# A change to a kernel

A Trainium2 kernel in raw Bass for eight cores. Each change is traced through the code before it is run; then its result is given, and at the end why.

## The inputs

From the reference program:

~~~python
kernel_name = 'mk_prb_d1_jaxref_1024_89fc54'
def setup_inputs(seed: int = 0):
    np.random.seed(seed)
    _w = jnp.asarray
    def _L0_attn_setup():
        import jax, jax.numpy as jnp
        import numpy as np
        W_SEG = 2048
        R = 4
        OFFSET = 0
        H = 16
        C = 1024
        M = W_SEG // R
        def _mha(xi, w_in, b_in, w_out, b_out):
            b, s, m, c = xi.shape
            dh = c // H
            qkv = jnp.einsum('bsmc,ec->bsme', xi, w_in) + b_in
            q, k, v = jnp.split(qkv, 3, axis=-1)
            q = q.reshape(b, s, m, H, dh)
            k = k.reshape(b, s, m, H, dh)
            v = v.reshape(b, s, m, H, dh)
            scores = jnp.einsum('bsqhd,bskhd->bshqk', q, k) / jnp.sqrt(jnp.asarray(dh, xi.dtype))
            causal = jnp.tril(jnp.ones((m, m), dtype=bool))
            scores = jnp.where(causal, scores, jnp.asarray(-1000000000.0, xi.dtype))
            p = jax.nn.softmax(scores, axis=-1)
            o = jnp.einsum('bshqk,bskhd->bsqhd', p, v).reshape(b, s, m, c)
            return jnp.einsum('bsmc,oc->bsmo', o, w_out) + b_out
        key = jax.random.key(seed)
        k1, k2, k3, k4, k5 = jax.random.split(key, 5)
        x = jax.random.normal(k1, (4, 8192, C), dtype=jnp.float32)
        w_in = jax.random.normal(k2, (3 * C, C), dtype=jnp.float32) * C ** (-0.5)
        b_in = jnp.zeros((3 * C,), dtype=jnp.float32)
        w_out = jax.random.normal(k3, (C, C), dtype=jnp.float32) * C ** (-0.5)
        b_out = jnp.zeros((C,), dtype=jnp.float32)
        return {'x': x, 'w_in': w_in, 'b_in': b_in, 'w_out': w_out, 'b_out': b_out}
    _L0_attn_in = _L0_attn_setup()
    def _L0_ffn_setup():
        import jax, jax.numpy as jnp
        import numpy as np
        B, T, C = (4, 8192, 1024)
        E, I, IS, K = (8, 128, 256, 6)
        key = jax.random.key(seed)
        ks = jax.random.split(key, 8)
        s = 0.02
        return {'x': jax.random.normal(ks[0], (B, T, C), dtype=jnp.float32), 'w1': jax.random.normal(ks[1], (E, C, I), dtype=jnp.float32) * s, 'w2': jax.random.normal(ks[2], (E, C, I), dtype=jnp.float32) * s, 'w3': jax.random.normal(ks[3], (E, I, C), dtype=jnp.float32) * s, 'ws1': jax.random.normal(ks[4], (C, IS), dtype=jnp.float32) * s, 'ws2': jax.random.normal(ks[5], (C, IS), dtype=jnp.float32) * s, 'ws3': jax.random.normal(ks[6], (IS, C), dtype=jnp.float32) * s, 'wr': jax.random.normal(ks[7], (C, E), dtype=jnp.float32) * s}
    _L0_ffn_in = _L0_ffn_setup()
    _d = {
        "L0_attn_x": _L0_attn_in["x"],
        "L0_attn_w_in": _L0_attn_in["w_in"],
        "L0_attn_b_in": _L0_attn_in["b_in"],
        "L0_attn_w_out": _L0_attn_in["w_out"],
        "L0_attn_b_out": _L0_attn_in["b_out"],
        "L0_ffn_w1": _L0_ffn_in["w1"],
        "L0_ffn_w2": _L0_ffn_in["w2"],
        "L0_ffn_w3": _L0_ffn_in["w3"],
        "L0_ffn_ws1": _L0_ffn_in["ws1"],
        "L0_ffn_ws2": _L0_ffn_in["ws2"],
        "L0_ffn_ws3": _L0_ffn_in["ws3"],
        "L0_ffn_wr": _L0_ffn_in["wr"],
    }
    _x0 = _d["L0_attn_x"]
    _d["L0_attn_x"] = jax.random.normal(jax.random.fold_in(jax.random.key(seed), 1), (4, 8192, 1024), dtype=_x0.dtype)
    del _x0
    return _d
~~~

## The kernel

This version passes the check below. Parts that the changes do not touch are left out, as marked.

~~~python
import contextlib
import numpy as np
import concourse.bass as bass
import concourse.mybir as mybir
from concourse.bass_utils import run_bass_kernel_spmd
F32 = mybir.dt.float32
BF16 = mybir.dt.bfloat16
AF = mybir.ActivationFunctionType
ALU = mybir.AluOpType
AX = mybir.AxisListType.X
f32 = np.float32
P = 128
C = 1024
CI = 8
E = 8
NQ = 4
NB = 10
EPS = f32(1e-5)
NEG = -1.0e9
TINY = 2.0e-38
GROUPS = ((0, 1), (0, 2), (0, 3), (0, 0), (1, 1), (1, 2), (1, 3), (1, 0))
NTILE = 32
ATT0 = (12, 28)
UNITS = ("s0", "s1", 0, 1, 2, 3)
NRES = 3
NPB = 6
NWQK = 2
BATCH = [(n,) for n in range(8)] + [(n, n + 1) for n in range(8, 16, 2)] + [(n,) for n in range(16, NTILE)]
BATCH_OF = {n: k for k, b in enumerate(BATCH) for n in b}
def shared_steps(g):
    for n in range(4 * g, 4 * g + 4):
        yield ("gu", n, "s0")
    yield ("rank", g)
    for n in range(4 * g, 4 * g + 4):
        yield ("gu", n, "s1")
        if n == 4 * g:
            yield ("gate", g)
def attention_steps(seg, fill):
    yield ("q", seg, 0)
    yield ("k", seg, 0)
    for kc in range(NQ):
        yield ("v", seg, 0, kc)
    for hp in range(8):
        yield ("score", seg, hp, 0)
        if hp < 7:
            yield ("q", seg, hp + 1)
        yield ("pnorm", seg, hp, 0)
        yield ("score", seg, hp, 1)
        if hp < 7:
            yield ("k", seg, hp + 1)
        yield ("pnorm", seg, hp, 1)
        yield ("score", seg, hp, 2)
        if 2 <= hp <= 5:
            yield ("v", seg, 1, hp - 2)
        yield ("down", fill + hp, 0)
        yield ("pnorm", seg, hp, 2)
        yield ("score", seg, hp, 3)
        yield ("down", fill + hp, 1)
        if hp >= 1:
            yield ("av", seg, hp - 1)
        yield ("pnorm", seg, hp, 3)
        if seg == 0 and hp % 2 == 1:
            yield ("wo", hp // 2)
def first_steps():
    early = {3: [(0, "s0"), (1, "s0")], 4: [(2, "s0"), (3, "s0")], 5: [(0, "s1")], 6: [(1, "s1")]}
    for n in range(8):
        yield ("ln_stat", n)
        yield ("ln_sd", n)
        if n > 0:
            yield ("xt", n - 1)
        yield ("ln_norm", n)
        for piece in early.get(n - 1, ()):
            yield ("gu_mm", *piece)
    yield ("xt", 7)
    for n in range(4):
        yield ("gu_out", n, "s0")
    yield ("gu_out", 0, "s1")
    yield ("gu_out", 1, "s1")
    yield ("rank", 0)
    yield ("gu", 2, "s1")
    yield ("gu", 3, "s1")
    yield ("gate", 0)
    for n in range(4, 8):
        yield ("gu", n, "s0")
        if n < 7:
            yield ("ht", n - 4, "s1")
    yield ("rank", 1)
    units = [("gu", n, "s1") for n in range(4, 8)]
    units += [("gu", n, u) for u in (0, 1) for n in range(8)]
    units += [("gu", n, "s0") for n in range(8, 12)] + [("gu", n, "s1") for n in range(8, 12)]
    units += [("gu", n, u) for u in (0, 1) for n in range(8, 12)]
    units += [("gu", n, u) for u in (2, 3) for n in range(12)]
    after = {
        0: [("ht", 3, "s1"), ("gate", 1)],
        9: [("ln_stat", BATCH_OF[8])], 11: [("ln_sd", BATCH_OF[8])], 12: [("ln_norm", BATCH_OF[8]), ("ln_stat", BATCH_OF[10])],
        14: [("xt", 8), ("ln_sd", BATCH_OF[10])], 15: [("xt", 9), ("ln_norm", BATCH_OF[10])],
        18: [("xt", 10)], 19: [("xt", 11)],
        23: [("rank", 2)], 24: [("gate", 2)],
        37: [("ln_stat", BATCH_OF[12])], 39: [("ln_sd", BATCH_OF[12])], 40: [("ln_norm", BATCH_OF[12])],
        43: [("xt", 12)], 44: [("xt", 13), ("ln_stat", BATCH_OF[14])], 46: [("ln_sd", BATCH_OF[14])],
        47: [("ln_norm", BATCH_OF[14])], 50: [("xt", 14)], 51: [("xt", 15)],
    }
    waiting = []
    for m, (_, n, u) in enumerate(units):
        yield ("gu", n, u)
        if waiting and waiting[0][0] <= m - 4:
            yield ("ht", *waiting.pop(0)[1])
        if by_pe(n, u):
            waiting.append((m, (n, u)))
        yield from after.get(m, ())
def steps():
    yield from first_steps()
    for n in range(4):
        if n < 2:
            yield ("ln_stat", BATCH_OF[16 + n])
        yield ("down", n, 0)
        yield ("down", n, 1)
        if n < 2:
            yield ("ln_sd", BATCH_OF[16 + n])
            yield ("ln_norm", BATCH_OF[16 + n])
    yield from attention_steps(0, 4)
    for g in range(3, 7):
        yield from shared_steps(g)
        if g == 3:
            yield ("av", 0, 7)
        for n in range(4 * g, 4 * g + 4):
            if g == 3:
                yield ("wo", 4 + n % 4)
            for u in range(4):
                yield ("gu", n, u)
                if n < 26 and u < 3:
                    yield (("ln_stat", "ln_sd", "ln_norm")[u], BATCH_OF[n + 6])
            if g in (4, 5):
                yield ("down", n - 4, 0)
                yield ("down", n - 4, 1)
            if n == 21:
                yield ("wv", 2)
    yield from attention_steps(1, 20)
    yield from shared_steps(7)
    yield ("av", 1, 7)
    for n in range(28, 32):
        for u in range(4):
            yield ("gu", n, u)
    for n in range(28, 32):
        yield ("down", n, 0)
        yield ("down", n, 1)
def by_pe(n, u):
    return n < 12 and u in ("s1", 0, 1)
GU_NO = {}
TR_NO = {}
for _st, *_at in steps():
    if _st in ("gu", "gu_mm"):
        GU_NO[tuple(_at)] = len(GU_NO)
    elif _st in ("xt", "ht"):
        TR_NO[(_st, *_at)] = len(TR_NO)
NHS = 4
NHE = 8
H_AT = {}
for _n, _u in GU_NO:
    if _u == "s1":
        H_AT[(_n, _u)] = ("p" if 4 <= _n < 8 else "s", _n % NHS)
    elif _u != "s0":
        H_AT[(_n, _u)] = ("e", sum(k[0] == "e" for k in H_AT.values()) % NHE)
for _n in range(NTILE):
    H_AT[(_n, "s0")] = H_AT[(_n, "s1")]
H_DONE = {}
_sent = {}
for _n, _u in GU_NO:
    if _u == "s0":
        continue
    if by_pe(_n, _u):
        H_DONE[(_n, _u)] = ("pe", TR_NO[("ht", _n, _u)] + 1)
        continue
    if _n >= 12 and _u in (0, 1, 2):
        continue
    _at = H_AT[(_n, 0 if _n >= 12 and _u == 3 else _u)]
    _sent[_at] = _sent.get(_at, 0) + 1
    H_DONE[(_n, _u)] = ("dma", _at, _sent[_at])
    if _n >= 12 and _u == 3:
        for _k in range(3):
            H_DONE[(_n, _k)] = H_DONE[(_n, 3)]
H_BEFORE = {}
_last = {}
for _n, _u in GU_NO:
    if _u == "s1":
        continue
    _k = (_n, "s1") if _u == "s0" else (_n, _u)
    H_BEFORE[(_n, _u)] = _last.get(H_AT[_k])
    _last[H_AT[_k]] = _k
E_BANK = {}
# ... lines 191 to 197 left out
H_SENT = {}
for _a in ATT0:
    for (_n, _u), (_how, *_done) in H_DONE.items():
        if _n < _a and _how == "dma":
            H_SENT[(_a, _done[0])] = max(_done[1], H_SENT.get((_a, _done[0]), 0))
def p_sent(slot, seg):
    return len(range(slot, 32 * (seg + 1), NPB))
GU_LAST = {n: max(GU_NO[(n, u)] for u in UNITS) for n in range(NTILE)}
def build_nc():
    nc = bass.Bass("TRN2", target_bir_lowering=False)
    dx = nc.dram_tensor("x", [4096, C], F32, kind="ExternalInput").ap()
    dout = nc.dram_tensor("out", [4096, C], F32, kind="ExternalOutput").ap()
    dwqk = nc.dram_tensor("wqk", [8, 2, P, 4, 256], F32, kind="ExternalInput").ap()
    dwv = nc.dram_tensor("wv", [2, 4, P, 2, 512], F32, kind="ExternalInput").ap()
    dwo = nc.dram_tensor("wo", [CI, P, C], F32, kind="ExternalInput").ap()
    dbqk = nc.dram_tensor("bqk", [P, 16], F32, kind="ExternalInput").ap()
    dbv = nc.dram_tensor("bv", [P, 8], F32, kind="ExternalInput").ap()
    dbo = nc.dram_tensor("bo", [1, C], F32, kind="ExternalInput").ap()
    dwgu = nc.dram_tensor("wgu", [4, 4, P, 2, 512], F32, kind="ExternalInput").ap()
    dwsh = nc.dram_tensor("wsh", [4, P, 2, 520], F32, kind="ExternalInput").ap()
    dw3 = nc.dram_tensor("w3", [NB, P, C], F32, kind="ExternalInput").ap()
    xv = dx.rearrange("(s q p r) c -> s r q p c", s=2, q=NQ, p=P, r=4)
    ov = dout.rearrange("(s q p r) c -> s r q p c", s=2, q=NQ, p=P, r=4)
    ctx = contextlib.ExitStack()
    with ctx:
        A = ctx.enter_context
        Wgu = A(nc.sbuf_tensor("Wgu", [P, 4, CI, 512], BF16))
        Wsh = A(nc.sbuf_tensor("Wsh", [P, CI, 520], BF16))
        W3 = A(nc.sbuf_tensor("W3", [P, NB, C], BF16))
        Wo = A(nc.sbuf_tensor("Wo", [P, CI, C], BF16))
        Wqk = A(nc.sbuf_tensor("Wqk", [P, NWQK, CI, 256], BF16))
        Wv = A(nc.sbuf_tensor("Wv", [P, CI, 512], BF16))
        bqk = A(nc.sbuf_tensor("bqk_sb", [P, 16], F32))
        bv = A(nc.sbuf_tensor("bv_sb", [P, 8], F32))
        bo = A(nc.sbuf_tensor("bo_sb", [P, C], F32))
        ident = A(nc.sbuf_tensor("ident", [P, P], BF16))
        cmask = A(nc.sbuf_tensor("cmask", [P, P], BF16))
        tie = A(nc.sbuf_tensor("tie", [P, E, E], F32))
        XF = A(nc.sbuf_tensor("XF", [P, 2, C], F32))
        xn_tm = A(nc.sbuf_tensor("xn_tm", [P, 2, C], BF16))
        XN = A(nc.sbuf_tensor("XN", [P, 8, CI, P], BF16))
        bns = A(nc.sbuf_tensor("bns", [P, 2, 2, 6], F32))
        mv = A(nc.sbuf_tensor("mv", [P, 4, 2], F32))
        sd = A(nc.sbuf_tensor("sd", [P, 4], F32))
        rs = A(nc.sbuf_tensor("rs", [P, 4], F32))
        zc = A(nc.sbuf_tensor("zc", [P, NQ, E], F32))
        zm = A(nc.sbuf_tensor("zm", [P, NQ], F32))
        zy = A(nc.sbuf_tensor("zy", [P, NQ, E], F32))
        zt = A(nc.sbuf_tensor("zt", [P, NQ, E], F32))
        zd = A(nc.sbuf_tensor("zd", [P, NQ, E, E], F32))
        rank = A(nc.sbuf_tensor("rank", [P, NQ, E], F32))
        zq = A(nc.sbuf_tensor("zq", [P, NQ, E], F32))
        zw = A(nc.sbuf_tensor("zw", [P, NQ, E], F32))
        zs = A(nc.sbuf_tensor("zs", [P, NQ], F32))
        gate = A(nc.sbuf_tensor("gate", [P, 16, E], F32))
        sil = A(nc.sbuf_tensor("sil", [P, 4, 256], BF16))
        hss = A(nc.sbuf_tensor("hss", [P, NHS, 256], BF16))
        hse = A(nc.sbuf_tensor("hse", [P, NHE, 256], BF16))
        HT = A(nc.sbuf_tensor("HT", [P, 8, NB, P], BF16))
        res = A(nc.sbuf_tensor("res", [P, NRES, C], F32))
        Qs = A(nc.sbuf_tensor("Qs", [P, 2, 512], BF16))
        Ks = A(nc.sbuf_tensor("Ks", [P, 2, 512], BF16))
        Vs = A(nc.sbuf_tensor("Vs", [P, NQ, C], BF16))
        Pb = A(nc.sbuf_tensor("Pb", [P, 3, NQ, 2, P], BF16))
        PT = A(nc.sbuf_tensor("PT", [P, 2, 12, 256], BF16))
        OFM = A(nc.sbuf_tensor("OFM", [P, CI, 512], BF16))
        nmx = A(nc.sbuf_tensor("nmx", [P, 4, 2], F32))
        zz = A(nc.sbuf_tensor("zz", [P, 4, 2], F32))
        rz = A(nc.sbuf_tensor("rz", [P, 4, 2], F32))
        PS = A(nc.psum_tensor("PS", [P, 8, 512], F32))
        XFalt = Wqk[:, :, :, :].rearrange("p s c k -> p (s c k)").bitcast(F32)
        PTflat = PT[:, :, :, :].rearrange("p s b q -> p (s b q)")
        XFalt2 = Wv[:, :, :].rearrange("p c k -> p (c k)").bitcast(F32)
        def xf(n):
            if 4 <= n < 8:
                return XFalt2[:, C * (n - 4):C * (n - 3)] if n < 6 else res[:, n - 6, :]
            k = n % 4 if n < 16 else n % 2
            return XF[:, k, :] if k < 2 else XFalt[:, C * (k - 2):C * (k - 1)]
        def xn_at(n):
            if 4 <= n < 12:
                return Wo[:, n - 4, :].rearrange("p (c t) -> p c t", c=CI)
            return XN[:, n % 8, :, :]
        def ht_at(n):
            if n < 4:
                return PTflat[:, 1280 * n:1280 * (n + 1)].rearrange("p (b t) -> p b t", b=NB)
            return HT[:, (n - 4) % 8, :, :]
        def h_at(n, u):
            kind, k = H_AT[(n, u)]
            return {"s": hss, "e": hse, "p": Pb[:, 0].rearrange("p c h k -> p c (h k)")}[kind][:, k, :]
        def pb_at(slot):
            if slot < 3:
                return Pb[:, slot]
            h = hss[:, :, :] if slot == 5 else hse[:, 4 * (slot - 3):4 * (slot - 2), :]
            return h.rearrange("p c (h k) -> p c h k", h=2)
        def h_block(u):
            return 8 if u == "s1" else 2 * u
        def ps_bf16(b):
            return PS[:, b, :].bitcast(BF16).rearrange("p (b t) -> p b t", t=P)
        def x_of(n):
            s, r = GROUPS[n // 4]
            return xv[s, r, n % 4]
        def o_of(n):
            s, r = GROUPS[n // 4]
            return ov[s, r, n % 4]
        def sem(name):
            return A(nc.semaphore(name))
        d_x0 = [sem(f"d_x0{i}") for i in range(8)]
        d_x = [sem(f"d_x{i}") for i in range(4)]
        d_xt = [sem(f"d_xt{i}") for i in range(2)]
        d_h = {("s", i): sem(f"d_hs{i}") for i in range(NHS)}
        d_h.update({("e", i): sem(f"d_he{i}") for i in range(NHE)})
# ... lines 309 to 314 left out
        d_w3 = sem("d_w3")
        d_wo = sem("d_wo")
        d_wqk = [sem(f"d_wqk{i}") for i in range(NWQK)]
        d_wv = sem("d_wv")
        g_const = sem("g_const")
        g_bo = sem("g_bo")
        p_gu = sem("p_gu")
        p_dn = sem("p_dn")
        p_q = sem("p_q")
# ... lines 324 to 347 left out
        a_av = sem("a_av")
        a_tr = sem("a_tr")
        def wait_x(eng, n):
            if n < 8:
                eng.wait_ge(d_x0[n], 16)
            elif n < 16:
                eng.wait_ge(d_x[n % 4], 16 * (n // 4 - 1))
            else:
                eng.wait_ge(d_x[n % 2], 16 * (2 + (n - 16) // 2 + 1))
        with nc.Block() as block:
            @block.sync
            def _(sy):
                for n in range(8):
                    sy.dma_start(out=xf(n), in_=x_of(n)).then_inc(d_x0[n], 16)
                for st, *at in steps():
                    if st == "ln_norm":
                        for n in BATCH[at[0]]:
                            if n < 16:
                                continue
                            sy.wait_ge(v_xn, n + 1)
                            sy.wait_ge(p_gu, GU_LAST[n - 16 if n < 20 else n - 8] + 1)
                            sy.dma_start_transpose(out=xn_at(n), in_=xn_tm[:, n % 2, :]).then_inc(d_xt[n % 2], 16)
                    elif st == "gu":
                        n, u = at
# ... lines 372 to 388 left out
                    elif st == "pnorm":
# ... lines 390 to 397 left out
                        nb = 2 * (j + 1)
                        b0 = 0 if j < 2 else 4
                        sy.dma_start_transpose(
                            out=PT[:, n % 2, b0:b0 + nb, 128 * (j % 2):128 * (j % 2) + 128],
# ... lines 402 to 407 left out
            def _(gp):
                gp.dma_start(out=Wsh[:].rearrange("p (a b) k -> p a b k", a=4),
                             in_=dwsh.rearrange("a p b k -> p a b k")).then_inc(d_wsh, 16)
                def load_wgu(u):
                    gp.dma_start(out=Wgu[:, u].rearrange("p (a b) k -> p a b k", a=4),
                                 in_=dwgu[u].rearrange("a p b k -> p a b k")).then_inc(d_wgu[u], 16)
# ... lines 414 to 425 left out
                gp.affine_select(
                    tie[:], tie[:], pattern=[[1, E], [-1, E]], compare_op=ALU.is_ge,
                    fill=TINY, base=-1, channel_multiplier=0).then_inc(g_const, 1)
                def load_wqk(n):
                    if n >= NWQK:
                        gp.wait_ge(p_k, n - NWQK + 1)
                    gp.dma_start(out=Wqk[:, n % NWQK].rearrange("p (a b) k -> p a b k", a=2),
                                 in_=dwqk[n % 8].rearrange("a p b k -> p a b k")).then_inc(d_wqk[n % NWQK], 16)
                def load_wv(i):
                    if i > 0:
                        gp.wait_ge(p_v, 4 * i)
                    gp.dma_start(out=Wv[:].rearrange("p (a b) k -> p a b k", a=4),
                                 in_=dwv[i % 2].rearrange("a p b k -> p a b k")).then_inc(d_wv, 16)
                def load_x(n):
                    gp.dma_start(out=xf(n), in_=x_of(n)).then_inc(d_x[n % 4 if n < 16 else n % 2], 16)
                def load_res(m):
                    if m >= NRES:
                        gp.wait_ge(d_out[m % NRES], 16 * (m // NRES))
                    gp.dma_start(out=res[:, m % NRES, :], in_=x_of(m)).then_inc(d_res[m % NRES], 16)
                gp.wait_ge(d_x0[6], 16)
                load_wgu(0)
                for n in range(8, 12):
                    gp.wait_ge(v_xn, n - 7)
                    load_x(n)
                    if n == 9:
                        load_wgu(1)
                load_wgu(2)
                gp.dma_start(out=bqk[:], in_=dbqk).then_inc(d_bias, 16)
                gp.dma_start(out=bv[:], in_=dbv).then_inc(d_bias, 16)
                gp.dma_start(out=bo[:], in_=dbo.broadcast_to([P, C])).then_inc(d_bias, 16)
                load_wgu(3)
                gp.wait_ge(v_xn, 8)
                for m in range(NRES):
                    load_res(m)
                gp.dma_start(out=W3[:], in_=dw3.rearrange("b p c -> p b c")).then_inc(d_w3, 16)
                for st, *at in steps():
                    if st == "ln_norm":
                        for n in BATCH[at[0]]:
                            k = n + 4 if n < 14 else n + 2
                            if n < 8 or n in (14, 15) or k >= NTILE:
                                continue
                            gp.wait_ge(v_xn, n + 1)
                            load_x(k)
                        if at[0] == BATCH_OF[14]:
                            gp.wait_ge(v_xn, 16)
                            load_wqk(0)
                            load_wv(0)
                            load_wqk(1)
                    elif st == "wo":
                        (k,) = at
                        if k == 0:
                            gp.wait_ge(p_gu, max(GU_LAST[n] for n in range(4, 12)) + 1)
                        gp.dma_start(out=Wo[:, k, :], in_=dwo[k], max_dma_last_dim=2048).then_inc(d_wo, 16)
                    elif st == "wv":
                        load_wv(*at)
                    elif st == "k":
                        seg, hp = at
                        n = 8 * seg + hp
                        if n + NWQK < 16:
                            load_wqk(n + NWQK)
                    elif st == "v":
                        seg, half, kc = at
                        i = 2 * seg + half
                        if kc == 3 and i in (0, 2):
                            load_wv(i + 1)
                    elif st == "down" and at[1] == 1:
                        m = at[0]
                        if m + 1 in range(12, 16) or m + 1 in range(28, 32):
                            k = (m + 1) % NRES
                            gp.wait_ge(d_res[k], 16 * ((m + 1) // NRES + 1))
                            gp.wait_ge(d_bias, 48)
                            gp.tensor_tensor(res[:, k, :], res[:, k, :], bo[:], op=ALU.add).then_inc(g_bo, 1)
                        gp.wait_ge(v_add, 2 * m + 2)
                        gp.dma_start(out=o_of(m), in_=res[:, m % NRES, :]).then_inc(d_out[m % NRES], 16)
                        if 0 < m < NTILE - 2:
                            load_res(m + 2)
            @block.tensor
            def _(t_):
                free = {}
                def bank_wait(*banks):
                    for b in banks:
                        if b in free:
                            t_.wait_ge(*free[b])
                for st, *at in steps():
                    if st in ("gu", "gu_mm"):
                        n, u = at
                        i = GU_NO[(n, u)]
                        b = 2 + i % 6
                        if u == "s0":
                            if n < 16:
                                t_.wait_ge(a_tr, TR_NO[("xt", n)] + 1)
                            else:
                                t_.wait_ge(d_xt[n % 2], 16 * ((n - 16) // 2 + 1))
                            t_.wait_ge(d_wsh, 16)
                            w, k0, nk = Wsh, 0, 264
                        elif u == "s1":
                            w, k0, nk = Wsh, 264, 256
                        else:
                            t_.wait_ge(d_wgu[u], 16)
                            w, k0, nk = Wgu[:, u], 0, 512
                        bank_wait(b)
                        xn = xn_at(n)
                        for ci in range(CI):
                            ins = t_.matmul(PS[:, b, 0:nk], xn[:, ci, :], w[:, ci, k0:k0 + nk],
                                            start=(ci == 0), stop=(ci == CI - 1))
                        ins.then_inc(p_gu, 1)
                        free[b] = (v_h, i + 1)
                    elif st == "xt":
                        (n,) = at
                        i = TR_NO[("xt", n)]
                        b = i % 2
                        if n == 0:
                            t_.wait_ge(g_const, 6)
                        t_.wait_ge(v_xn, n + 1)
                        bank_wait(b)
                        for ci in range(CI):
                            ins = t_.transpose(ps_bf16(b)[:, ci, :], xn_tm[:, n % 2, P * ci:P * (ci + 1)], ident[:])
                        ins.then_inc(p_tr, 1)
                        free[b] = (a_tr, i + 1)
                    elif st == "ht":
                        n, u = at
                        i = TR_NO[("ht", n, u)]
                        b = i % 2
                        t_.wait_ge(v_h, GU_NO[(n, u)] + 1)
# ... lines 550 to 552 left out
                        ins.then_inc(p_tr, 1)
                        free[b] = (a_tr, i + 1)
                    elif st == "down":
                        m, h = at
                        ht = ht_at(m)
                        attended = m - 12 if 12 <= m < 16 else m - 28
                        if h == 0:
                            for how, *done in sorted({H_DONE[(m, u)] for u in UNITS[1:]}, key=str):
                                if how == "pe":
                                    t_.wait_ge(a_tr, done[0])
                                else:
                                    t_.wait_ge(d_h[done[0]], 16 * done[1])
                            if m == 0:
                                t_.wait_ge(d_w3, 16)
                            if m in ATT0:
                                t_.wait_ge(d_wo, 8 * 16)
                                t_.wait_ge(a_av, 8 if m == 12 else 16)
                        cols = slice(512 * h, 512 * (h + 1))
                        bank_wait(h)
                        for k in range(NB):
                            ins = t_.matmul(PS[:, h, :], ht[:, k, :], W3[:, k, cols], start=(k == 0),
                                            stop=(k == NB - 1 and not 0 <= attended < 4))
                        if 0 <= attended < 4:
                            for k in range(CI):
                                ins = t_.matmul(PS[:, h, :], OFM[:, k, 128 * attended:128 * (attended + 1)],
                                                Wo[:, k, cols], start=False, stop=(k == CI - 1))
                        ins.then_inc(p_dn, 1)
                        free[h] = (v_add, 2 * m + h + 1)
                    elif st in ("q", "k"):
                        seg, hp = at
                        n = 8 * seg + hp
                        k = 0 if st == "q" else 1
                        s0 = ATT0[seg] % 8
                        if st == "q" and hp == 0:
                            if seg == 0:
                                t_.wait_ge(a_tr, TR_NO[("xt", 15)] + 1)
                            else:
                                for a in (30, 31):
                                    t_.wait_ge(d_xt[a % 2], 16 * ((a - 16) // 2 + 1))
                        t_.wait_ge(d_wqk[n % NWQK], 16 * (n // NWQK + 1))
                        b = E_BANK[(st, n)]
                        bank_wait(b)
                        for ci in range(CI):
                            ins = t_.matmul(PS[:, b, :], Wqk[:, n % NWQK, ci, 128 * k:128 * (k + 1)],
                                            XN[:, s0:s0 + 4, ci, :], start=(ci == 0), stop=(ci == CI - 1))
                        ins.then_inc((p_q, p_k)[k], 1)
                        free[b] = ((v_q, a_k)[k], n + 1)
                    elif st == "v":
                        seg, half, kc = at
                        i = 8 * seg + 4 * half + kc
                        b = E_BANK[("v", i)]
                        t_.wait_ge(d_wv, 16 * (2 * seg + half + 1))
                        bank_wait(b)
                        for ci in range(CI):
                            ins = t_.matmul(PS[:, b, :], XN[:, ATT0[seg] % 8 + kc, ci, :], Wv[:, ci, :],
                                            start=(ci == 0), stop=(ci == CI - 1))
                        ins.then_inc(p_v, 1)
                        free[b] = (a_v, i + 1)
                    elif st == "score":
                        seg, hp, j = at
                        n = 8 * seg + hp
                        i = 4 * n + j
                        b = 4 + 2 * (i % 2)
                        w = 128 * (j + 1)
                        if j == 0:
                            t_.wait_ge(v_q, n + 1)
                            t_.wait_ge(a_k, n + 1)
                        bank_wait(b, b + 1)
                        for h in range(2):
                            hd = slice(64 * h, 64 * (h + 1))
                            t_.matmul(PS[:, b + h, 0:w], Qs[hd, n % 2, 128 * j:128 * (j + 1)], Ks[hd, n % 2, 0:w],
                                      start=True, stop=False)
                        for h in range(2):
# ... lines 626 to 629 left out
                    elif st == "av":
# ... lines 631 to 633 left out
                        for j in range(4):
                            i = 4 * n + j
                            t_.wait_ge(d_p[i % NPB], 16 * (i // NPB + 1))
                        t_.wait_ge(a_v, 8 * seg + (4 if hp < 4 else 8))
                        bank_wait(b)
                        for half in range(2):
                            nc_ = 2 * (half + 1)
                            for c in range(nc_):
                                q0 = 128 if c == nc_ - 1 else 0
                                for h in range(2):
                                    ins = t_.matmul(
                                        PS[64 * h:64 * (h + 1), b, 256 * half + q0:256 * (half + 1)],
                                        Vs[:, c, 128 * hp + 64 * h:128 * hp + 64 * (h + 1)],
                                        PT[:, n % 2, 4 * half + 2 * c + h, q0:256],
                                        start=(c == 0), stop=(c == nc_ - 1))
                        ins.then_inc(p_av, 1)
                        free[b] = (a_av, n + 1)
            @block.vector
            def _(v):
                for st, *at in steps():
# ... lines 654 to 663 left out
                    elif st == "ln_norm":
# ... lines 665 to 669 left out
                        for n in BATCH[k]:
                            c = n % 4
                            if 2 <= n < 18:
                                v.wait_ge(p_tr, TR_NO[("xt", n - 2)] + 1)
                            elif n >= 18:
                                v.wait_ge(d_xt[n % 2], 16 * ((n - 16) // 2))
                            v.tensor_scalar(
                                out=xn_tm[:, n % 2, :], in0=xf(n), scalar1=mv[:, c, 0:1], scalar2=rs[:, c:c + 1],
                                op0=ALU.subtract, op1=ALU.mult).then_inc(v_xn, 1)
                    elif st == "rank":
# ... lines 680 to 682 left out
                        v.wait_ge(v_zc, 4 * g + 4)
                        v.tensor_reduce(zm[:], zc[:], axis=AX, op=ALU.max).then_inc(v_z, 1)
                        v.tensor_tensor(zd[:], zc[:, :, None, :].broadcast_to([P, NQ, E, E]),
                                        zc[:, :, :, None].broadcast_to([P, NQ, E, E]), op=ALU.subtract).then_inc(v_z, 1)
                        v.wait_ge(v_z, 5 * g + 1)
                        v.tensor_tensor(zy[:], zc[:], zm[:, :, None].broadcast_to([P, NQ, E]),
                                        op=ALU.subtract).then_inc(v_z, 1)
                        v.wait_ge(v_z, 5 * g + 2)
                        v.tensor_tensor(zd[:], zd[:], tie[:, None, :, :].broadcast_to([P, NQ, E, E]),
                                        op=ALU.is_ge).then_inc(v_z, 1)
                        v.wait_ge(v_z, 5 * g + 4)
                        v.tensor_reduce(rank[:], zd[:], axis=AX, op=ALU.add).then_inc(v_z, 1)
                    elif st == "gate":
# ... lines 696 to 711 left out
                        v.wait_ge(v_zg, 7 * g + 6)
                        v.tensor_tensor(gate[:, a:a + 4, :], zw[:], zs[:, :, None].broadcast_to([P, NQ, E]),
                                        op=ALU.mult).then_inc(v_zg, 1)
                    elif st in ("gu", "gu_out"):
# ... lines 716 to 721 left out
                        if H_BEFORE.get((n, u)):
                            for seg in range(2):
                                if H_BEFORE[(n, u)][0] < ATT0[seg] <= n:
                                    kind, k = H_AT[(n, u)]
                                    slot = 5 if kind == "s" else 3 + k // 4
                                    v.wait_ge(d_p[slot], 16 * p_sent(slot, seg))
                            how, *done = H_DONE[H_BEFORE[(n, u)]]
                            if how == "pe":
                                v.wait_ge(p_tr, done[0])
                            else:
                                v.wait_ge(d_h[done[0]], 16 * done[1])
                        if u in ("s0", "s1"):
# ... lines 734 to 736 left out
                            v.tensor_tensor(h[:, k:k + 128], s[:, 0:128], PS[:, b, 128:256], op=ALU.mult).then_inc(v_h, 1)
                        else:
                            v.wait_ge(v_zg, 7 * (n // 4) + 7)
                            for k in range(2):
# ... lines 741 to 745 left out
                    elif st == "down":
                        m, h = at
                        sl = m % NRES
                        if m in range(12, 16) or m in range(28, 32):
                            v.wait_ge(g_bo, m - 11 if m < 16 else m - 23)
                        else:
                            v.wait_ge(d_res[sl], 16 * (m // NRES + 1))
                        cols = slice(512 * h, 512 * (h + 1))
                        v.wait_ge(p_dn, 2 * m + h + 1)
                        v.tensor_tensor(res[:, sl, cols], PS[:, h, :], res[:, sl, cols], op=ALU.add).then_inc(v_add, 1)
                    elif st == "q":
# ... lines 757 to 762 left out
                        if n >= 2:
                            v.wait_ge(p_sc, 4 * (n - 1))
                        v.tensor_scalar(out=Qs[:, n % 2, :], in0=PS[:, b, :], scalar1=bqk[:, hp:hp + 1], scalar2=0.125,
                                        op0=ALU.add, op1=ALU.mult).then_inc(v_q, 1)
                    elif st == "score":
# ... lines 768 to 770 left out
                        v.wait_ge(p_sc, i + 1)
                        v.tensor_reduce(nmx[:, i % 4, :], PS[:, b:b + 2, 0:128 * (j + 1)], axis=AX, op=ALU.max,
                                        negate=True).then_inc(v_mx, 1)
                    elif st == "pnorm":
# ... lines 775 to 784 left out
            def _(s):
                for st, *at in steps():
                    if st == "ln_sd":
# ... lines 788 to 790 left out
                        if BATCH[k][0] >= 4:
                            s.wait_ge(v_rs, BATCH_OF[BATCH[k][-1] - 4] + 1)
                        s.activation(out=sd[:, n0:n0 + nn], in_=mv[:, n0:n0 + nn, 1], func=AF.Sqrt, bias=EPS).then_inc(a_sd, 1)
                    elif st in ("gu", "gu_out"):
                        n, u = at
                        i = GU_NO[(n, u)]
                        b = 2 + i % 6
                        nk = 128 if u in ("s0", "s1") else 256
                        s.wait_ge(p_gu, i + 1)
                        if i >= 4:
                            s.wait_ge(v_h, i - 3)
                        s.activation(out=sil[:, i % 4, 0:nk], in_=PS[:, b, 0:nk], func=AF.Silu).then_inc(a_sil, 1)
                    elif st == "rank":
# ... lines 804 to 807 left out
                        s.activation(out=zt[:], in_=zy[:], func=AF.Tanh, scale=0.5).then_inc(a_t, 1)
                    elif st == "xt":
                        (n,) = at
                        i = TR_NO[("xt", n)]
                        s.wait_ge(p_tr, i + 1)
                        s.activation(out=xn_at(n), in_=ps_bf16(i % 2), func=AF.Identity).then_inc(a_tr, 1)
                    elif st == "ht":
                        n, u = at
                        i = TR_NO[("ht", n, u)]
                        k = h_block(u)
                        s.wait_ge(p_tr, i + 1)
                        s.activation(out=ht_at(n)[:, k:k + 2, :], in_=ps_bf16(i % 2)[:, 0:2, :],
                                     func=AF.Identity).then_inc(a_tr, 1)
                    elif st == "k":
                        seg, hp = at
# ... lines 823 to 827 left out
                        if n >= 2:
                            s.wait_ge(p_sc, 4 * (n - 1))
                        s.activation(out=Ks[:, n % 2, :], in_=PS[:, b, :], func=AF.Identity,
                                     bias=bqk[:, 8 + hp:9 + hp]).then_inc(a_k, 1)
                    elif st == "v":
                        seg, half, kc = at
                        i = 8 * seg + 4 * half + kc
                        s.wait_ge(p_v, i + 1)
                        if seg == 1 and kc == 0:
                            s.wait_ge(p_av, 4 if half == 0 else 8)
                        s.activation(out=Vs[:, kc, 512 * half:512 * (half + 1)], in_=PS[:, E_BANK[("v", i)], :],
                                     func=AF.Identity).then_inc(a_v, 1)
                    elif st == "score":
# ... lines 841 to 844 left out
                        if i >= NPB:
                            s.wait_ge(d_p[i % NPB], 16 * (i // NPB))
                        if i % 32 < NPB and i % NPB >= 3:
                            for k in range(4):
                                place = ("s", k) if i % NPB == 5 else ("e", 4 * (i % NPB - 3) + k)
                                if (ATT0[seg], place) in H_SENT:
                                    s.wait_ge(d_h[place], 16 * H_SENT[(ATT0[seg], place)])
                        for h in range(2):
                            s.activation(out=pb_at(i % NPB)[:, 0:j + 1, h, :],
# ... lines 854 to 856 left out
                    elif st == "av":
# ... lines 858 to 860 left out
                        if n == 8:
                            s.wait_ge(p_dn, 32)
                        s.activation(out=OFM[:, hp, :], in_=PS[:, E_BANK[("av", n)], :], func=AF.Identity,
                                     bias=bv[:, hp:hp + 1]).then_inc(a_av, 1)
    return nc
def kernel(**inputs):
    xfull = np.ascontiguousarray(inputs["L0_attn_x"])
# ... lines 868 to 874 left out
    def by_runs(a, w):
        return np.ascontiguousarray(w.reshape(a, CI // a, P, -1).transpose(0, 2, 1, 3))
# ... lines 877 to 892 left out
        b, half = k // 2, k % 2
# ... lines 894 to 899 left out
        b, half = k // 2, k % 2
# ... lines 901 to 903 left out
~~~

## The check

Each version is built for the chip and then run in the instruction-level simulator with its race detector on. The run must end, and the outputs must be finite and agree with the reference within bounds. A version can fail by a data race, a semaphore race, a deadlock, NaN or inf, wrong values, a read of memory that it has not written, or a refusal by the build. The simulator fills memory that was never written with NaN and refuses most reads of bytes that still belong to an earlier tile.

## Change 1, to the kernel above

~~~diff
--- before.py
+++ after.py
@@ -36,10 +36,6 @@
         if n == 4 * g:
             yield ("gate", g)
 def attention_steps(seg, fill):
-    yield ("q", seg, 0)
-    yield ("k", seg, 0)
-    for kc in range(NQ):
-        yield ("v", seg, 0, kc)
     for hp in range(8):
         yield ("score", seg, hp, 0)
         if hp < 7:
@@ -59,8 +55,6 @@
         if hp >= 1:
             yield ("av", seg, hp - 1)
         yield ("pnorm", seg, hp, 3)
-        if seg == 0 and hp % 2 == 1:
-            yield ("wo", hp // 2)
 def first_steps():
     early = {3: [(0, "s0"), (1, "s0")], 4: [(2, "s0"), (3, "s0")], 5: [(0, "s1")], 6: [(1, "s1")]}
     for n in range(8):
@@ -108,9 +102,14 @@
         if by_pe(n, u):
             waiting.append((m, (n, u)))
         yield from after.get(m, ())
+        if m in (54, 55, 56, 57):
+            yield ("v", 0, 0, m - 54)
 def steps():
     yield from first_steps()
     for n in range(4):
+        if n == 3:
+            yield ("q", 0, 0)
+            yield ("k", 0, 0)
         if n < 2:
             yield ("ln_stat", BATCH_OF[16 + n])
         yield ("down", n, 0)
@@ -124,8 +123,6 @@
         if g == 3:
             yield ("av", 0, 7)
         for n in range(4 * g, 4 * g + 4):
-            if g == 3:
-                yield ("wo", 4 + n % 4)
             for u in range(4):
                 yield ("gu", n, u)
                 if n < 26 and u < 3:
@@ -133,8 +130,17 @@
             if g in (4, 5):
                 yield ("down", n - 4, 0)
                 yield ("down", n - 4, 1)
+            if n == 19:
+                yield ("wqk", 8)
             if n == 21:
+                yield ("wqk", 9)
+            if n == 23:
                 yield ("wv", 2)
+            if n == 26:
+                for kc in range(NQ):
+                    yield ("v", 1, 0, kc)
+                yield ("q", 1, 0)
+                yield ("k", 1, 0)
     yield from attention_steps(1, 20)
     yield from shared_steps(7)
     yield ("av", 1, 7)
@@ -275,7 +281,11 @@
             return XF[:, k, :] if k < 2 else XFalt[:, C * (k - 2):C * (k - 1)]
         def xn_at(n):
             if 4 <= n < 12:
-                return Wo[:, n - 4, :].rearrange("p (c t) -> p c t", c=CI)
+                k = n - 4
+                place = (OFM[:, 2 * k:2 * k + 2, :].rearrange("p a t -> p (a t)") if k < 4 else
+                         Pb[:, k - 3].rearrange("p c h k -> p (c h k)") if k < 6 else
+                         (Qs, Ks)[k - 6][:, :, :].rearrange("p a t -> p (a t)"))
+                return place.rearrange("p (c t) -> p c t", c=CI)
             return XN[:, n % 8, :, :]
         def ht_at(n):
             if n < 4:
@@ -458,6 +468,7 @@
                 for m in range(NRES):
                     load_res(m)
                 gp.dma_start(out=W3[:], in_=dw3.rearrange("b p c -> p b c")).then_inc(d_w3, 16)
+                load_wv(0)
                 for st, *at in steps():
                     if st == "ln_norm":
                         for n in BATCH[at[0]]:
@@ -466,22 +477,20 @@
                                 continue
                             gp.wait_ge(v_xn, n + 1)
                             load_x(k)
+                        if at[0] == BATCH_OF[10]:
+                            gp.dma_start(out=Wo[:], in_=dwo.rearrange("k p c -> p k c")).then_inc(d_wo, 16)
                         if at[0] == BATCH_OF[14]:
                             gp.wait_ge(v_xn, 16)
                             load_wqk(0)
-                            load_wv(0)
                             load_wqk(1)
-                    elif st == "wo":
-                        (k,) = at
-                        if k == 0:
-                            gp.wait_ge(p_gu, max(GU_LAST[n] for n in range(4, 12)) + 1)
-                        gp.dma_start(out=Wo[:, k, :], in_=dwo[k], max_dma_last_dim=2048).then_inc(d_wo, 16)
+                    elif st == "wqk":
+                        load_wqk(*at)
                     elif st == "wv":
                         load_wv(*at)
                     elif st == "k":
                         seg, hp = at
                         n = 8 * seg + hp
-                        if n + NWQK < 16:
+                        if n + NWQK < 16 and n + NWQK not in (8, 9):
                             load_wqk(n + NWQK)
                     elif st == "v":
                         seg, half, kc = at
@@ -565,7 +574,7 @@
                             if m == 0:
                                 t_.wait_ge(d_w3, 16)
                             if m in ATT0:
-                                t_.wait_ge(d_wo, 8 * 16)
+                                t_.wait_ge(d_wo, 16)
                                 t_.wait_ge(a_av, 8 if m == 12 else 16)
                         cols = slice(512 * h, 512 * (h + 1))
                         bank_wait(h)
~~~

### Trace

1. Hunks in order.
- `attention_steps` loses the opening q, k and four v steps, and the "wo" steps go.
- `first_steps` gains `("v", 0, 0, m - 54)` after units 54 to 57.
- `steps` puts q and k of segment 0 before `down 3`. It also adds ("wqk", 8) after n=19, ("wqk", 9) after n=21, wv 2 after n=23, and v, v, v, v, q, k of segment 1 after n=26.
- `xn_at` for tiles 4..11 moves from Wo to OFM, Pb[1..2], Qs and Ks.
- `load_wv(0)` moves up behind W3. Wo becomes one DMA at BATCH_OF[10], and `d_wo` is awaited at 16.
- `load_wqk(8)` and `load_wqk(9)` leave the k steps.

2. New places of tiles 4..11. One tile takes 1024 bf16 per partition. OFM[:, 2k:2k+2, :] is 2*512, Pb[:, 1] is 4*2*128, and Qs is 2*512, so shapes fit. Pb[:, 0] holds the "p" h slots and stays separate. Could Qs be overwritten while tile 10 is still read? Its last reader is gu (10,3), unit 58. DVE writes Qs after `p_q` from q(0,0), which PE issues after unit 59. Ks is likewise behind `p_k`. Pb[1] is written by the score exponentials after PE's scores, and OFM after `p_av`. Those later increments on PE come after the reads. No overlap remains.

3. Wo. Nothing else now lives in it, so the DMA needs no wait for readers. The cast fp32 to bf16 is issued from GpSimd, the only queue the Trainium skill (DMA page) permits for a cast. One DMA gives 16, matching `t_.wait_ge(d_wo, 16)`.

4. `load_wv(0)`. Wv shares bytes with XFalt2, that is xf(4) and xf(5). The queue has already passed `gp.wait_ge(v_xn, 8)`, so both tiles are normalised. Counts: i=0 gives 16, i=1 gives 32 after `p_v` 4, i=2 gives 48 after `p_v` 8, i=3 gives 64 after `p_v` 12. PE waits for 16*(2*seg+half+1), in agreement.

5. Wqk counts. Loads 0, 2, 4, 6 give d_wqk[0] 64, and load 8, behind `p_k` >= 7, gives 80. PE q(1,0) waits 16*(8//2+1) = 80. Load 9 waits `p_k` >= 8. Both p_k values are reached in segment 0, before n=19. No cycle.

6. Early v of segment 0. Formerly q(0,0) ran first and waited `a_tr` for xt 15; now the v matmuls precede it. They read XN[4..7], tiles 12..15, written by ACT. Is xt 15 (after unit 51) covered? GU_NO of unit m is 12+m: eight entries for tiles 0..3, four for s0 of 4..7. Unit 54 is i=66, bank 2; unit 55 is i=67, bank 3. The E_BANK assignment is left out (lines 191 to 197), so the exact bank cannot be stated. Should v0 use bank 2, `bank_wait` asks v_h >= 67, whose sil activation is behind xt 15 on ACT, a strict FIFO queue; later v steps then follow on PE. This place stays undecided by printed lines.

7. Moved v of segment 1. Steps after n=26 are v(1,0,0..3), then q(1,0). The v branch reads `XN[:, ATT0[seg] % 8 + kc, ci, :]` with ATT0[1]=28, hence XN[4..7]: tiles 28..31. These are written by SP's `dma_start_transpose(out=xn_at(n), ...)` with `then_inc(d_xt[n % 2], 16)`.
- The wait for them is in the q branch: for 30 and 31, `t_.wait_ge(d_xt[a % 2], 128)`. In the old order q came before v, so it covered v. Now it sits behind all four v's.
- v itself waits only `d_wv` >= 48 and its bank.

8. Does an earlier PE wait reach those transposes? The gu s0 waits for groups 3..6 end at tile 26 with d_xt[0] >= 96 and tile 27 with d_xt[1] >= 96. Tile 28 needs 112 on [0], 29 needs 112 on [1], and 30 and 31 need 128. Group 7's s0 waits come after segment 1's attention.

9. Does DVE carry it indirectly? ln_norm of 30 waits d_xt[0] >= 16*((30-16)//2) = 112, and of 31 waits d_xt[1] >= 112. Those cover tiles 28 and 29 once PE waits on a later v_h. Nothing in ln_norm waits for 128, since there is no tile 32.

10. Could h traffic cover tile 31? Its transpose is issued at the ln_norm step inside n=25, u=2. DVE's gu (26,u) waits through H_BEFORE: four e slots per tile and eight in all, so the former holder is tile 24, sent after (24,3). That send precedes the issue of tile 31's transpose. The send of tile 25, issued after it, is first awaited by gu (27,u), behind the new v steps. No down step runs in n=24..26 either, as `if g in (4, 5)` excludes group 6. The `d_wv` wait concerns a GpSimd load whose own wait is `p_v` >= 8.

11. Could SP's queue order help? The Trainium skill (DMA page) says completion is not FIFO per issuing engine and that the ordering available is the completion semaphore. SP lines 372 to 388 are left out, but a wait there could help only if its result reached PE; the printed PE, DVE and ACT waits before v(1,0,3) carry no d_xt value of 128. ACT's v waits `p_v` and `p_av`, both after or apart from the matmul's read.

12. What does v(1,0,3) then meet? XN[7] last held tile 23, whose readers are finished by `p_gu` at GU_LAST[23]. The transpose of tile 31 writes the same bytes while PE may read them. About five gu steps lie between, so values may well come out right by timing, but no semaphore orders the pair. Tile 30 in XN[6] has the same gap: nothing waits d_xt[0] >= 128.

13. The other places give no certain stop: later v steps use `p_av` 4 before rewriting Vs, and q(1,0) meets `p_sc` 28 already reached. Forecast: the race detector reports the SP transposes of tiles 30 and 31 against PE's moved v matmuls. A data race is the expected first failure; wrong values would need an actual delay of the DMA.

Verdict before the run: it fails with a data race (chance of passing: 7 in 100).

### Result

The version failed with a data race.

~~~text
RaceCondition: Single-core race (core 0)
READ(XN) without proper synchronization with prior op WRITE(XN) that updates d_xt1 to 128, but this READ only waited on d_xt1 >= 112. The prior op is SDMA packets on HWDGE queue of SP (qSPDynamicHW) engines 0,1,2,3,4,5,6,7,8,9,10,11,12,13,14,15 (#108 on engine 0).
Prior Instruction I-315 :  SP DmaTransposeAnt out=[dt.bfloat16@XN_set+7168:[[8192, 128], [128, 8], [1, 128]]] in=[dt.bfloat16@xn_tm_set+1024:[[2048, 128], [1, 1024]]] tile_src_rows=16 tile_src_cols=128  update:S[d_xt1]+=16
Current Instruction I-3851 :  PE Matmult out=[dt.float32@PS_set+1536:[[4096, 128], [1, 512]]] in=[dt.bfloat16@Wv_set:[[4096, 128], [1, 512]], dt.bfloat16@XN_set+7168:[[8192, 128], [1, 128]]] start_tensor_calc=True stop_tensor_calc=False tile_size=(128, 128) tile_position=(0, 0) 
~~~

## Trying a fix

Steps 7 to 12 found this: I-3851 is v(1,0,3) reading XN[7], I-315 tile 31's transpose; 112 is tile 29's count, 128 tile 31's. The v branch must wait itself. Segment 0's early v, left open in step 6, gets its own a_tr wait.

~~~diff
--- before.py
+++ after.py
@@ -611,4 +611,10 @@
                         i = 8 * seg + 4 * half + kc
                         b = E_BANK[("v", i)]
+                        if half == 0 and kc == 0:
+                            if seg == 0:
+                                t_.wait_ge(a_tr, TR_NO[("xt", 15)] + 1)
+                            else:
+                                for a in (30, 31):
+                                    t_.wait_ge(d_xt[a % 2], 16 * ((a - 16) // 2 + 1))
                         t_.wait_ge(d_wv, 16 * (2 * seg + half + 1))
                         bank_wait(b)
~~~

Before v(1,0,0), PE now waits for 128 on both d_xt semaphores, which covers tiles 28 to 31. SP's transpose of tile 31 needs only p_gu from tile 23 and v_xn 32, both due before the wait, so no cycle appears. Segment 0's a_tr count is produced after unit 51, before v(0,0,0). The remaining risk is a hidden fault in segment 1, mainly in the left-out E_BANK assignment for the moved steps. Chance of passing: 85 in 100.

The patched version passed the check.

The run bears out the cause and the patch cures the fault; the patched version was not run on a chip. It gives up overlap of the first three segment 1 v steps with tile 31's transpose. The segment 0 wait was not tested alone. "needs only" omits SP's earlier steps, partly left out. The q waits are now redundant.

## Why change 1 failed

A semaphore value below a DMA's full completion count does not show that its data has landed: the rule comes from the message and from the Trainium skill's DMA page. Before the change, q stood first on PE and its wait covered v too. A chip could read tile 23's old values in XN[7], so the hazard is real there; whether timing would hide it was not run.

The trace in hindsight. Steps 7 to 10 decided it: v lost q's wait, and no printed wait that reaches PE covers tile 31.

Step 12 is likely false in "Tile 30 in XN[6] has the same gap", and step 13 repeats it in "tiles 30 and 31". Tile 30's transpose is issued at n=24, u=2, before the send of (24,3). DVE's gu (26,0) awaits that send through H_BEFORE, and PE can inherit it through `v_h`. If both use all 16 engines of SP's queue, the strongly ordered increment covers tile 30. The message names only tile 31, although v(1,0,2) comes first. SP's send lines and E_BANK are left out. The patched version awaits the full count for both tiles.

Step 6 rested on left-out E_BANK lines. The message reports nothing there, and the patched version adds the `xt` 15 wait.

To carry over. When steps are reordered on an engine, list the waits written only in the step that used to come first, and check that each moved step reading the same buffer still has a wait ahead of it, its own or inherited from another engine, that covers the write it reads.
